# A change to a kernel

A Trainium2 kernel in raw Bass. Each change is traced through the code before it is run; then its result is given, and at the end why.

## The inputs

The reference program's inputs, by name, type and shape:

~~~text
r_dense: float32 [512, 128]
ids: int32 [512, 26]
tbl_0: float32 [12500, 128]
tbl_1: float32 [125000, 128]
tbl_2: float32 [1250, 128]
tbl_3: float32 [12500, 128]
tbl_4: float32 [1000, 128]
tbl_5: float32 [1000, 128]
tbl_6: float32 [1000, 128]
tbl_7: float32 [12500, 128]
tbl_8: float32 [12500, 128]
tbl_9: float32 [1250, 128]
tbl_10: float32 [12500, 128]
tbl_11: float32 [1250, 128]
tbl_12: float32 [1000, 128]
tbl_13: float32 [1250, 128]
tbl_14: float32 [1250, 128]
tbl_15: float32 [1250, 128]
tbl_16: float32 [1000, 128]
tbl_17: float32 [12500, 128]
tbl_18: float32 [1250, 128]
tbl_19: float32 [12500, 128]
tbl_20: float32 [12500, 128]
tbl_21: float32 [1250, 128]
tbl_22: float32 [1250, 128]
tbl_23: float32 [1000, 128]
tbl_24: float32 [1250, 128]
tbl_25: float32 [1250, 128]
W_top1: float32 [479, 512]
b_top1: float32 [512]
W_top2: float32 [512, 256]
b_top2: float32 [256]
W_top3: float32 [256, 1]
~~~

## The kernel

This version passes the check below.

~~~python
from contextlib import ExitStack
import concourse.bass as bass
from concourse import mybir
P = 128
BATCH = 512
TILES = BATCH // P
D = 128
SIZES = [12500, 125000, 1250, 12500, 1000, 1000, 1000, 12500, 12500, 1250, 12500, 1250, 1000, 1250, 1250, 1250, 1000,
         12500, 1250, 12500, 12500, 1250, 1250, 1000, 1250, 1250]
FIELDS = len(SIZES)
PLACES = FIELDS + 1
PAD = 32
SAMPLES = 4
H1 = 512
H2 = 256
ONEHOT = [4, 5, 6, 12, 16, 23, 2, 9]
K_OH = len(ONEHOT)
OH_ROWS = 125
OH_CHUNKS = [SIZES[f] // OH_ROWS for f in ONEHOT]
KINDS = sorted(set(OH_CHUNKS))
MOST = max(OH_CHUNKS)
TABLES = 3
HEAD = 2
PARTS = 3
HOTS = 8
ACT_EVERY = 4
MERGED = 4
GATHERED = [f for f in range(FIELDS) if f not in ONEHOT]
PLACE_FIELDS = ONEHOT + GATHERED
FIRST = 1 + K_OH
ROW_TILES = 2
GROUPS = [(a, min(4, PLACES - a)) for a in range(FIRST, PLACES, 4)]
CHUNKS = 4
LOW = FIELDS - 4 * CHUNKS
SHARED = 3
LOW_AT = 4 * SHARED + LOW
QUADS = 4
BLOCKS = H1 // P
BIAS_AT = P - 1
HALVES = 4
QH = P // SAMPLES // HALVES
ACT_SAMPLES = 2
WARM_UP = 24
def timeline():
    steps = [("dense", 0, 0)]
    for i in range(K_OH):
        steps.append(("onehot", 0, i))
        if i >= K_OH - MERGED:
            steps.append(("rows", 0, i - (K_OH - MERGED)))
    steps += [("rows", 0, g) for g in range(MERGED, len(GROUPS))]
    for t in range(TILES - 1):
        steps += [("gram", t, 0), ("gram", t, 1), ("rows", t + 1, 0), ("gram", t, 2), ("gram", t, 3)]
        if t:
            steps += [("layer1", t - 1, 0), ("layer1", t - 1, 1)]
        steps += [("rows", t + 1, g) for g in range(1, len(GROUPS))]
        if t:
            steps += [("layer2", t - 1, 0)]
    t = TILES - 1
    steps += [("gram", t, h) for h in range(HALVES)]
    steps += [("layer1", t - 1, 0), ("layer1", t - 1, 1), ("layer1", t, 0), ("layer2", t - 1, 0), ("layer1", t, 1),
              ("layer2", t, 0)]
    return steps
STEPS = timeline()
def banks_filled(step):
    return sum(kind in ("dense", "onehot", "rows") for kind, _, _ in STEPS[:STEPS.index(step) + 1])
def transposes(step):
    return sum(kind in ("dense", "rows") for kind, _, _ in STEPS[:STEPS.index(step) + 1])
def first_hot(i):
    return sum(OH_CHUNKS[:i])
def split_parts(i, c):
    return 1 if i == 0 and c < HEAD else i + 2
def units_ready(t, u):
    return t + 1 + (u if t == TILES - 1 else 0)
def by_scalar(k):
    return k % ACT_EVERY == ACT_EVERY - 1
def hots_made(k, scalar):
    return sum(by_scalar(x) == scalar for x in range(k + 1))
def dlrm_tower(nc, dense, ids, ids_oh, tbls, w1, w2, b2, w3, out):
    f32, f32r, i32 = mybir.dt.float32, mybir.dt.float32r, mybir.dt.int32
    ALU, ACT = mybir.AluOpType, mybir.ActivationFunctionType
    with ExitStack() as ctx:
        def sb(name, shape, dt=f32):
            return ctx.enter_context(nc.sbuf_tensor(name, shape, dt))
        def pb(name, shape):
            return ctx.enter_context(nc.psum_tensor(name, shape, f32))
        def sem(name):
            return ctx.enter_context(nc.semaphore(name))
        idx = sb("idx", [P, TILES, FIELDS], i32)
        dense_sb = sb("dense_sb", [P, TILES, D])
        rows = sb("rows", [P, ROW_TILES, len(GATHERED), D])
        XT = sb("XT", [P, BATCH, PAD])
        Zt = sb("Zt", [P, CHUNKS, BATCH])
        Zlow = sb("Zlow", [LOW, 2, LOW, P])
        w1_sb = sb("w1_sb", [P, CHUNKS + 1, H1])
        w2_sb = sb("w2_sb", [P, BLOCKS, H2])
        b2_sb = sb("b2_sb", [P, H2])
        w3_sb = sb("w3_sb", [P, H2])
        ident = sb("ident", [P, P])
        h1 = sb("h1", [P, BLOCKS, P])
        h2 = sb("h2", [P, H2])
        h2w = sb("h2w", [P, H2])
        y = sb("y", [P, TILES])
        ids_bc = sb("ids_bc", [OH_ROWS, TABLES, BATCH], i32)
        rownum_i = sb("rownum_i", [OH_ROWS, len(KINDS), MOST], i32)
        rownum = sb("rownum", [OH_ROWS, len(KINDS), MOST])
        minus_row = sb("minus_row", [OH_ROWS, len(KINDS), MOST])
        table = sb("table", [OH_ROWS, TABLES, MOST * D])
        t_hi = sb("t_hi", [OH_ROWS, PARTS, MOST * D], f32r)
        t_lo = sb("t_lo", [OH_ROWS, PARTS, MOST * D], f32r)
        hot = sb("hot", [OH_ROWS, HOTS, BATCH], f32r)
        apart = sb("apart", [OH_ROWS, 2, BATCH])
        tp = pb("tp", [P, 2, BATCH])
        gr = pb("gr", [P, 2, QH, SAMPLES, PAD])
        l1 = pb("l1", [P, BLOCKS, P])
        l2 = pb("l2", [P, 2 * H2])
        idx_in, dense_in, w1_in, w2_in = sem("idx_in"), sem("dense_in"), sem("w1_in"), sem("w2_in")
        ids_in = [sem(f"ids_in{i}") for i in range(K_OH)]
        table_in = [sem(f"table_in{i}") for i in range(K_OH)]
        rows_in = [[sem(f"rows_in{t}_{g}") for g in range(len(GROUPS))] for t in range(TILES)]
        low_in = [sem(f"low_in{t}") for t in range(TILES)]
        y_out = sem("y_out")
        ident_zero, ident_ready, xt_ready, zt_ready = (
            sem("ident_zero"), sem("ident_ready"), sem("xt_ready"), sem("zt_ready"))
        iota_ready, rownum_ready = sem("iota_ready"), sem("rownum_ready")
        hi_ready, lo_ready, apart_ready = sem("hi_ready"), sem("lo_ready"), sem("apart_ready")
        hot_dve, hot_act, hot_used = sem("hot_dve"), sem("hot_act"), sem("hot_used")
        tp_full, tp_empty = sem("tp_full"), sem("tp_empty")
        gram_full, gram_dve, gram_act = sem("gram_full"), sem("gram_dve"), sem("gram_act")
        l1_full, h1_ready, l2_full = sem("l1_full"), sem("h1_ready"), sem("l2_full")
        h2_sum, y_ready = sem("h2_sum"), sem("y_ready")
        def l1_block(t, u):
            if t < TILES - 1:
                return l1[:, u, :]
            return gr[:].rearrange("p h q s n -> p (h q s n)")[:, u * 2 * H2:u * 2 * H2 + P]
        block = ctx.enter_context(nc.Block())
        def low_stars(queue, t, quadrants):
            for g in quadrants:
                queue.dma_start(Zt[32 * g + LOW_AT:32 * g + LOW_AT + LOW, 0:-(-(LOW - g) // 4), t * P:(t + 1) * P],
                                Zlow[:, t % 2, g:LOW:4, :]).then_inc(low_in[t], 16)
        @block.sync
        def _(sp):
            sp.dma_start(idx[:], ids.rearrange("(t p) f -> p t f", p=P)).then_inc(idx_in, 16)
            for i, f in enumerate(ONEHOT):
                n = OH_CHUNKS[i]
                if i >= TABLES:
                    sp.wait_ge(lo_ready, split_parts(i - TABLES, MOST))
                sp.dma_start(table[:, i % TABLES, 0:n * D],
                             tbls[f].rearrange("(p c) d -> p (c d)", c=n)).then_inc(table_in[i], 16)
                if i >= TABLES:
                    sp.wait_ge(hot_used, first_hot(i - TABLES + 1))
                sp.dma_start(ids_bc[:, i % TABLES, :],
                             ids_oh[i:i + 1, :].broadcast_to((OH_ROWS, BATCH))).then_inc(ids_in[i], 16)
                if i == 0:
                    sp.dma_start(dense_sb[:], dense.rearrange("(t p) d -> p t d", p=P)).then_inc(dense_in, 16)
            sp.dma_start(w1_sb[:], w1).then_inc(w1_in, 16)
            sp.dma_start(w2_sb[:], w2.rearrange("(j p) k -> p j k", p=P)).then_inc(w2_in, 16)
            sp.dma_start(b2_sb[:], b2.rearrange("(o k) -> o k", o=1).broadcast_to((P, H2))).then_inc(w2_in, 16)
            sp.dma_start(w3_sb[:], w3.rearrange("k o -> o k").broadcast_to((P, H2))).then_inc(w2_in, 16)
            def result(t):
                sp.wait_ge(y_ready, t + 1)
                with nc.allow_non_contiguous_dma(reason="one value per sample"):
                    sp.dma_start(out[t * P:(t + 1) * P, :], y[:, t:t + 1]).then_inc(y_out, 16)
            for t in range(TILES):
                sp.wait_ge(gram_dve, HALVES * (t + 1))
                sp.wait_ge(gram_act, HALVES * (t + 1))
                low_stars(sp, t, range(QUADS))
                if t:
                    result(t - 1)
            result(TILES - 1)
            sp.wait_ge(y_out, 16 * TILES)
        @block.gpsimd
        def _(pool):
            nc.gpsimd.memset(ident[:], 0.0).then_inc(ident_zero, 1)
            for v, n in enumerate(KINDS):
                nc.gpsimd.iota(rownum_i[:, v, :], pattern=[[1, MOST]], base=0,
                               channel_multiplier=n).then_inc(iota_ready, 1)
            pool.wait_ge(ident_zero, 1)
            nc.gpsimd.affine_select(out=ident[:], in_=ident[:], compare_op=ALU.not_equal, fill=1.0, base=0,
                                    pattern=[[-1, P]], channel_multiplier=1).then_inc(ident_ready, 1)
            pool.wait_ge(idx_in, 16)
            for t in range(TILES):
                for g, (a, n) in enumerate(GROUPS):
                    if t >= ROW_TILES:
                        pool.wait_ge(tp_full, transposes(("rows", t - ROW_TILES, g)))
                    for place in range(a, a + n):
                        f = PLACE_FIELDS[place - 1]
                        nc.gpsimd.indirect_dma_start(
                            rows[:, t % ROW_TILES, place - FIRST, :], None, tbls[f],
                            bass.IndirectOffsetOnAxis(ap=idx[:, t, f:f + 1], axis=0)).then_inc(rows_in[t][g], 16)
        @block.tensor
        def _(pe):
            banks, halves = 0, 0
            def early_part(t, u):
                units, tile = slice(u * P, (u + 1) * P), slice(t * P, (t + 1) * P)
                nc.tensor.matmul(l1_block(t, u), w1_sb[:, CHUNKS, units], XT[:, tile, 0], start=True, stop=False)
                for c in range(SHARED, CHUNKS):
                    nc.tensor.matmul(l1_block(t, u), w1_sb[:, c, units], Zt[:, c, tile], start=False, stop=False)
            pe.wait_ge(ident_ready, 1)
            for _ in range(WARM_UP):
                nc.tensor.transpose(l2[:, 0:P], ident[:], ident[:])
            for kind, t, i in STEPS:
                tile = slice(t * P, (t + 1) * P)
                bank = banks % 2
                if kind in ("dense", "rows", "onehot"):
                    if banks >= 2:
                        pe.wait_ge(tp_empty, banks - 1)
                    banks += 1
                if kind == "dense":
                    pe.wait_ge(dense_in, 16)
                    for j in range(TILES):
                        last = nc.tensor.transpose(tp[:, bank, j * P:(j + 1) * P], dense_sb[:, j, :], ident[:])
                    last.then_inc(tp_full, 1)
                elif kind == "rows":
                    a, n = GROUPS[i]
                    pe.wait_ge(rows_in[t][i], 16 * n)
                    for j in range(n):
                        last = nc.tensor.transpose(tp[:, bank, j * P:(j + 1) * P],
                                                   rows[:, t % ROW_TILES, a + j - FIRST, :], ident[:])
                    last.then_inc(tp_full, 1)
                elif kind == "onehot":
                    n = OH_CHUNKS[i]
                    for c in range(n):
                        k = first_hot(i) + c
                        pe.wait_ge(hi_ready, split_parts(i, c))
                        pe.wait_ge(lo_ready, split_parts(i, c))
                        pe.wait_ge(hot_act if by_scalar(k) else hot_dve, hots_made(k, by_scalar(k)))
                        nc.tensor.matmul(tp[:, bank, :], t_hi[:, i % PARTS, c * D:(c + 1) * D], hot[:, k % HOTS, :],
                                         start=c == 0, stop=False)
                        nc.tensor.matmul(tp[:, bank, :], t_lo[:, i % PARTS, c * D:(c + 1) * D], hot[:, k % HOTS, :],
                                         start=False, stop=c == n - 1).then_inc(hot_used, 1)
                elif kind == "gram":
                    pe.wait_ge(tp_empty, banks_filled(("rows", t, len(GROUPS) - 1)))
                    if halves == 0:
                        pe.wait_ge(xt_ready, 1)
                    if halves >= 2:
                        pe.wait_ge(gram_dve, halves - 1)
                        pe.wait_ge(gram_act, halves - 1)
                    for q in range(QH):
                        b = t * P + SAMPLES * (i * QH + q)
                        last = nc.tensor.matmul(gr[:, halves % 2, q, :, 0:FIELDS],
                                                XT[:, b:b + SAMPLES, :].rearrange("d s n -> d (s n)"),
                                                XT[:, b:b + SAMPLES, 1:PLACES], start=True, stop=True)
                    last.then_inc(gram_full, 1)
                    halves += 1
                elif kind == "layer1" and i == 0:
                    if t == 0:
                        pe.wait_ge(w1_in, 16)
                    elif t < TILES - 1:
                        pe.wait_ge(h1_ready, t)
                    pe.wait_ge(gram_dve, HALVES * (t + 1))
                    pe.wait_ge(gram_act, HALVES * (t + 1))
                    if t == TILES - 1:
                        for u in range(BLOCKS):
                            early_part(t, u)
                elif kind == "layer1":
                    pe.wait_ge(low_in[t], 16 * QUADS)
                    for u in range(BLOCKS):
                        if t < TILES - 1:
                            early_part(t, u)
                        for c in range(SHARED):
                            last = nc.tensor.matmul(l1_block(t, u), w1_sb[:, c, u * P:(u + 1) * P], Zt[:, c, tile],
                                                    start=False, stop=c == SHARED - 1)
                        if t == TILES - 1 or u == BLOCKS - 1:
                            last.then_inc(l1_full, 1)
                elif kind == "layer2":
                    if t == 0:
                        pe.wait_ge(w2_in, 3 * 16)
                    else:
                        pe.wait_ge(h2_sum, t)
                    for u in range(BLOCKS):
                        pe.wait_ge(h1_ready, units_ready(t, u))
                        last = nc.tensor.matmul(l2[:, 0:H2], h1[:, u, :], w2_sb[:, u, :], start=u == 0,
                                                stop=u == BLOCKS - 1)
                    last.then_inc(l2_full, 1)
        def copy_gram(copy, t, h, half, samples):
            for s in samples:
                first = h * QH * SAMPLES + s
                end = first + (QH - 1) * SAMPLES + 1
                for g in range(4):
                    copy(Zt[32 * g:32 * g + PLACES, :, t * P + first:t * P + end:SAMPLES].rearrange("n c q -> n q c"),
                         gr[32 * s:32 * s + PLACES, half, :, s, LOW + g:FIELDS:4])
                last = copy(Zlow[:, t % 2, :, first:end:SAMPLES].rearrange("n m q -> n q m"),
                            gr[32 * s:32 * s + LOW, half, :, s, 0:LOW])
            return last
        @block.scalar
        def _(act):
            banks, halves = 0, 0
            def high_part(i, c0, c1):
                act.wait_ge(table_in[i], 16)
                if i >= PARTS:
                    act.wait_ge(hot_used, first_hot(i - PARTS + 1))
                nc.scalar.copy(t_hi[:, i % PARTS, c0 * D:c1 * D],
                               table[:, i % TABLES, c0 * D:c1 * D]).then_inc(hi_ready, 1)
            def one_hot(i, k):
                made, c = hots_made(k, True), k - first_hot(i)
                act.wait_ge(ids_in[i], 16)
                act.wait_ge(rownum_ready, 2)
                if made > 2:
                    act.wait_ge(hot_act, made - 2)
                nc.scalar.activation(apart[:, made % 2, :], ids_bc[:, i % TABLES, :], ACT.Abs,
                                     bias=minus_row[:, KINDS.index(OH_CHUNKS[i]), c:c + 1]).then_inc(apart_ready, 1)
                act.wait_ge(apart_ready, made)
                if k >= HOTS:
                    act.wait_ge(hot_used, k - HOTS + 1)
                nc.scalar.activation(hot[:, k % HOTS, :], apart[:, made % 2, :], ACT.Relu, bias=1.0,
                                     scale=-1.0).then_inc(hot_act, 1)
            mine = [[k for k in range(first_hot(i), first_hot(i + 1)) if by_scalar(k)] for i in range(K_OH)]
            high_part(0, 0, HEAD)
            high_part(0, HEAD, OH_CHUNKS[0])
            one_hot(0, mine[0][0])
            high_part(1, 0, OH_CHUNKS[1])
            for kind, t, i in STEPS:
                if kind == "onehot":
                    for k in mine[i][1:]:
                        one_hot(i, k)
                    if i + 2 < K_OH:
                        high_part(i + 2, 0, OH_CHUNKS[i + 2])
                    if i + 1 < K_OH:
                        one_hot(i + 1, mine[i + 1][0])
                    act.wait_ge(hot_used, first_hot(i + 1))
                    nc.scalar.copy(XT[:, :, 1 + i], tp[:, banks % 2, :]).then_inc(tp_empty, 1)
                    banks += 1
                elif kind == "gram":
                    if halves == 0:
                        act.wait_ge(zt_ready, 1)
                    if i == 0 and t >= 2:
                        act.wait_ge(low_in[t - 2], 16 * QUADS)
                    act.wait_ge(gram_full, halves + 1)
                    copy_gram(nc.scalar.copy, t, i, halves % 2,
                              range(SAMPLES - ACT_SAMPLES, SAMPLES)).then_inc(gram_act, 1)
                    halves += 1
                elif kind in ("dense", "rows"):
                    act.wait_ge(tp_full, transposes((kind, t, i)))
                    if kind == "dense":
                        nc.scalar.copy(XT[:, :, 0], tp[:, banks % 2, :]).then_inc(tp_empty, 1)
                    else:
                        a, n = GROUPS[i]
                        nc.scalar.copy(
                            XT[:, t * P:(t + 1) * P, a:a + n],
                            tp[:, banks % 2, 0:n * P].rearrange("p (n b) -> p b n", n=n)).then_inc(tp_empty, 1)
                    banks += 1
        @block.vector
        def _(dve):
            halves = 0
            nc.vector.memset(Zt[:], 1.0).then_inc(zt_ready, 1)
            dve.wait_ge(iota_ready, len(KINDS))
            nc.vector.tensor_copy(rownum[:], rownum_i[:]).then_inc(rownum_ready, 1)
            nc.vector.tensor_scalar(minus_row[:], rownum_i[:], -1.0, None, ALU.mult).then_inc(rownum_ready, 1)
            dve.wait_ge(rownum_ready, 2)
            def low_part(i, c0, c1):
                dve.wait_ge(hi_ready, split_parts(i, c0))
                if i >= PARTS:
                    dve.wait_ge(hot_used, first_hot(i - PARTS + 1))
                nc.vector.tensor_tensor(t_lo[:, i % PARTS, c0 * D:c1 * D], table[:, i % TABLES, c0 * D:c1 * D],
                                        t_hi[:, i % PARTS, c0 * D:c1 * D].bitcast(f32),
                                        ALU.subtract).then_inc(lo_ready, 1)
            for kind, t, i in STEPS:
                if kind == "onehot":
                    dve.wait_ge(ids_in[i], 16)
                    for c in range(OH_CHUNKS[i]):
                        if i == 0 and c in (1, HEAD + 1):
                            low_part(0, *((0, HEAD) if c == 1 else (HEAD, OH_CHUNKS[0])))
                        if i + 1 < K_OH and c == OH_CHUNKS[i] // 2 + 1:
                            low_part(i + 1, 0, OH_CHUNKS[i + 1])
                        k = first_hot(i) + c
                        if not by_scalar(k):
                            if k >= HOTS:
                                dve.wait_ge(hot_used, k - HOTS + 1)
                            nc.vector.tensor_scalar(hot[:, k % HOTS, :], ids_bc[:, i % TABLES, :],
                                                    rownum[:, KINDS.index(OH_CHUNKS[i]), c:c + 1], None,
                                                    ALU.is_equal).then_inc(hot_dve, 1)
                    if i == K_OH - 1:
                        nc.vector.memset(XT[:, :, PLACES:PAD], 0.0).then_inc(xt_ready, 1)
                elif kind == "gram":
                    if halves == 0:
                        dve.wait_ge(zt_ready, 1)
                    if i == 0 and t >= 2:
                        dve.wait_ge(low_in[t - 2], 16 * QUADS)
                    dve.wait_ge(gram_full, halves + 1)
                    copy_gram(nc.vector.tensor_copy, t, i, halves % 2,
                              range(SAMPLES - ACT_SAMPLES)).then_inc(gram_dve, 1)
                    halves += 1
                elif kind == "layer1" and i == 1:
                    if t:
                        dve.wait_ge(l2_full, t)
                    if t < TILES - 1:
                        dve.wait_ge(l1_full, t + 1)
                        nc.vector.tensor_scalar(h1[:], l1[:], 0.0, None, ALU.max).then_inc(h1_ready, 1)
                    else:
                        for u in range(BLOCKS):
                            dve.wait_ge(l1_full, units_ready(t, u))
                            nc.vector.tensor_scalar(h1[:, u, :], l1_block(t, u), 0.0, None,
                                                    ALU.max).then_inc(h1_ready, 1)
                elif kind == "layer2":
                    dve.wait_ge(l2_full, t + 1)
                    if t == 0:
                        dve.wait_ge(w2_in, 3 * 16)
                    else:
                        dve.wait_ge(y_ready, t)
                    nc.vector.tensor_tensor(h2[:], l2[:, 0:H2], b2_sb[:], ALU.add).then_inc(h2_sum, 1)
                    dve.wait_ge(h2_sum, t + 1)
                    nc.vector.scalar_tensor_tensor(out=h2w[:], in0=h2[:], scalar=0.0, in1=w3_sb[:], op0=ALU.max,
                                                   op1=ALU.mult, accum_out=y[:, t:t + 1]).then_inc(y_ready, 1)
def kernel(**inputs):
    import numpy as np
    import concourse.bacc as bacc
    from concourse import mybir as mb
    from concourse.bass_utils import run_bass_kernel_spmd as run
    nc = bacc.Bacc("TRN2", target_bir_lowering=False, num_devices=1)
    place_of = {0: 0, **{f + 1: 1 + i for i, f in enumerate(PLACE_FIELDS)}}
    top1 = np.asarray(inputs["W_top1"])
    w1 = np.zeros((P, CHUNKS + 1, H1), top1.dtype)
    pairs = [sorted((place_of[n], place_of[m])) for n in range(PLACES) for m in range(n + 1, PLACES)]
    for row, (n, m) in enumerate(pairs):
        if m > LOW:
            c, g = divmod(m - LOW - 1, 4)
            w1[32 * g + n, c] = top1[row]
        else:
            c, g = divmod(m - 1, 4)
            w1[32 * g + LOW_AT + n, c] = top1[row]
    w1[BIAS_AT, CHUNKS - 1] = np.asarray(inputs["b_top1"])
    w1[:, CHUNKS] = top1[len(pairs):]
    ids = np.asarray(inputs["ids"])
    arrays = {"dense": inputs["r_dense"], "ids": ids, "ids_oh": ids[:, ONEHOT].T, "w1": w1, "w2": inputs["W_top2"],
              "b2": inputs["b_top2"], "w3": inputs["W_top3"]}
    arrays.update({f"tbl_{f}": inputs[f"tbl_{f}"] for f in range(FIELDS)})
    arrays = {n: np.ascontiguousarray(a) for n, a in arrays.items()}
    aps = {n: nc.dram_tensor(n, a.shape, mb.dt.from_np(a.dtype), kind="ExternalInput").ap() for n, a in arrays.items()}
    out = nc.dram_tensor("y_out_dram", (BATCH, 1), mb.dt.float32, kind="ExternalOutput").ap()
    dlrm_tower(nc, aps["dense"], aps["ids"], aps["ids_oh"], [aps[f"tbl_{f}"] for f in range(FIELDS)], aps["w1"],
               aps["w2"], aps["b2"], aps["w3"], out)
    r = run(nc, [arrays], core_ids=[0])
    return r.results[0]["y_out_dram"]
~~~

## The check

Each version is built for the chip and then run in the instruction-level simulator with its race detector on. The run must end, and the outputs must be finite and agree with the reference within bounds. A version can fail by a data race, a semaphore race, a deadlock, NaN or inf, wrong values, a read of memory that it has not written, or a refusal by the build. The simulator fills memory that was never written with NaN and refuses most reads of bytes that still belong to an earlier tile.

## Change 1, to the kernel above

~~~diff
--- before.py
+++ after.py
@@ -24,7 +24,7 @@
 PARTS = 3
 HOTS = 8
 ACT_EVERY = 4
-MERGED = 4
+MERGED = 3
 GATHERED = [f for f in range(FIELDS) if f not in ONEHOT]
 PLACE_FIELDS = ONEHOT + GATHERED
 FIRST = 1 + K_OH
@@ -48,13 +48,20 @@
         if i >= K_OH - MERGED:
             steps.append(("rows", 0, i - (K_OH - MERGED)))
     steps += [("rows", 0, g) for g in range(MERGED, len(GROUPS))]
+    steps += [("rows", 1, 0)]
     for t in range(TILES - 1):
-        steps += [("gram", t, 0), ("gram", t, 1), ("rows", t + 1, 0), ("gram", t, 2), ("gram", t, 3)]
+        last = [("rows", t + 1, g) for g in range(HALVES, len(GROUPS))]
+        for h in range(HALVES):
+            if h == HALVES - 1:
+                if t:
+                    steps += [("layer1", t - 1, 0), ("layer1", t - 1, 1)]
+            if h or t:
+                steps += [("rows", t + 1, h)]
+            if h == HALVES - 1 and not t:
+                steps += last
+            steps += [("gram", t, h)]
         if t:
-            steps += [("layer1", t - 1, 0), ("layer1", t - 1, 1)]
-        steps += [("rows", t + 1, g) for g in range(1, len(GROUPS))]
-        if t:
-            steps += [("layer2", t - 1, 0)]
+            steps += last + [("layer2", t - 1, 0)]
     t = TILES - 1
     steps += [("gram", t, h) for h in range(HALVES)]
     steps += [("layer1", t - 1, 0), ("layer1", t - 1, 1), ("layer1", t, 0), ("layer2", t - 1, 0), ("layer1", t, 1),
~~~

### Trace

1. The diff, hunk by hunk.
 - `MERGED = 4` becomes 3. This moves where `("rows", 0, g)` falls among the one-hot steps, and so the `tp` banks (2), `tp_full` and `tp_empty`.
 - `steps += [("rows", 1, 0)]` is placed before the first gram. It touches `rows` slot 1, a `tp` bank, and XT samples 128 to 255, places 9 to 12.
 - The `for t` loop is rewritten. Gather groups alternate with gram quarters, `layer1` of tile t-1 moves ahead of `("gram", t, 3)`, and `layer2` stays at the end. This touches `gr`, `l1`, `h1`, `Zt`, `Zlow`, `gram_*`, `l1_full`, `h1_ready` and `low_in`.
 - No buffer, shape, operand or engine instruction is new.

2. The lists. `GROUPS` is `range(9, 27, 4)`: (9,4), (13,4), (17,4), (21,4), (25,2), so five groups. `last` holds only g = 4.
 - Head: dense, onehot 0 to 5, rows(0,0), onehot 6, rows(0,1), onehot 7, rows(0,2), rows(0,3), rows(0,4), rows(1,0).
 - t = 0: gram(0,0), rows(1,1), gram(0,1), rows(1,2), gram(0,2), rows(1,3), rows(1,4), gram(0,3).
 - t = 1: rows(2,0), gram(1,0), rows(2,1), gram(1,1), rows(2,2), gram(1,2), layer1(0,0), layer1(0,1), rows(2,3), gram(1,3), rows(2,4), layer2(0).
 - t = 2: the same shape, with rows(3,g), layer1(1) and layer2(1).
 - Does any group appear twice or not at all? Tile 0 has 3 + 2, tile 1 has 1 + 3 + 1, and tiles 2 and 3 have 4 + 1 each. That makes twenty distinct entries, so `STEPS.index` is unambiguous.

3. `tp` banks. PE waits `tp_empty, banks - 1` with `banks` counted before the fill, and so needs the fill two earlier to be emptied.
 - rows(1,0): banks = 14, wait 13, emptied by the copy of rows(0,3).
 - rows(1,1): banks = 15, wait 14, which is rows(0,4).
 - rows(1,4): banks = 18, wait 17, which is rows(1,2).
 - rows(2,0): banks = 19, wait 18, which is rows(1,3).
 - ACT flips its `banks` on the same list and is the only incrementer of `tp_empty`, so both pick the same bank. The two engines are never in one `tp` bank together.

4. `tp_full`. Only dense and rows steps raise it, and `transposes()` counts the same list. rows(0,0) is 2, rows(0,4) is 6, rows(1,0) is 7. One-hot banks are guarded by `act.wait_ge(hot_used, first_hot(i + 1))`. Both counts follow the new order.

5. Could the later rows(0,0) starve a one-hot? PE at rows(0,0) needs `rows_in[0][0]` = 64, and Pool issues that after `idx_in` alone. At onehot 5, ACT's `high_part(7)` waits `hot_used` for first_hot(5) = 40, earned by onehots 0 to 4. `one_hot(6, ...)` takes k = 51 and waits 44, which PE reaches inside onehot 5. Neither needs rows(0,0), so there is no cycle.

6. Does gram(0,0) see complete XT data? It waits `banks_filled(("rows", 0, 4))` = 1 + 8 + 5 = 14 and `xt_ready` 1. rows(1,0), the 15th fill, may still be in copy, but it writes samples 128 to 255 while tile 0 grams read 0 to 127. gram(1,0) waits 19, the copy of rows(1,4). gram(2,0) waits 24 and gram(3,0) waits 29. Every tile's places are written before its first gram.

7. Gather slots. Pool for (2,g) waits `transposes(("rows", 0, g))`, and for (3,g) waits that of (1,g). The increment sits on the last transpose of the group, and matmuls complete in program order, so all the group's reads are over. rows(1,g) precedes PE's first use of tile 3 at t = 2, so Pool's wait is met before PE needs the data.

8. Gram halves. PE at count `halves` waits `gram_dve` and `gram_act` at halves - 1. gram(0,2) waits 1, gram(1,3) waits 6, gram(3,3) waits 14. Each half is 8·4·32 = 1024 fp32, two banks. VectorE reads quadrants 0 and 1, and ScalarE quadrants 2 and 3, of the same bank. By the Trainium skill's PSUM page, different quadrants of a bank may be accessed together. That split is independent of the step order.

9. ACT order against PE. ACT copies rows(1,3) and rows(1,4), then gram(0,3). PE issues the same order, needing for rows(1,4) only the copy of rows(1,2), which lies before gram(0,2) on ACT. At t = 1, ACT copies rows(2,0) before gram(1,0). PE transposes rows(2,0) first as well. No inverted pair exists.

10. The moved layer1(0). PE waits `w1_in` and both gram counts at 4, then `low_in[0]` at 64. Who raises it? SP does, in `low_stars(sp, 0, ...)`, after `gram_dve` and `gram_act` reach 4; the weights queued before need no gram. DVE and ACT reach 4 at gram(0,3), before anything of t = 1. DVE now waits `l1_full, 1` between gram(1,2) and gram(1,3), and PE raises it before gram(1,3). PE's gram(1,3) needs only count 6, already given by gram(1,1). The new interleave does not close on itself.

11. Data of the moved layer. Its reads are `Zt[:, c, tile]` of tile 0 and XT place 0. Meanwhile DVE and ACT may write Zt at tile 1 columns from gram(1,2), which are disjoint. `Zlow[:, 0]` is next written by gram(2,0), after the `low_in[0]` wait on both engines. `Zlow[:, 1]` at gram(3,0) waits `low_in[1]`, raised by SP after count 8, before SP's `result(0)`.

12. `l1`, `h1`, `l2`. layer1(1,0) waits `h1_ready, 1`, so `l1` has been read. DVE's write of `h1` for t = 1 waits `l2_full, 1`, raised by layer2(0) at the end of t = 1, earlier on PE than layer1(1). layer1(2,0) waits 2, and the DVE write waits `l2_full` 2, which layer2(1) raises. `l2` is rewritten only after `h2_sum`. DVE's layer2(1) waits `y_ready` 1 before it rewrites `h2`.

13. SP: after `low_stars` 1 comes `result(0)`, waiting `y_ready` 1 from layer2(0), which needs no later low DMA. After `low_stars` 2 comes `result(1)`, from layer2(1), at the end of t = 2, ahead of tile 3. The tail is unchanged. layer1(3,0) writes `gr` only after gram counts of 16, and `l1_full` reads 3 before it and 4 + u after, as `units_ready` says.

14. Weighing. The riskiest new access is layer1(t-1) ahead of gram(t,3), for both a cycle and a Zt overlap. SP's `wait_ge(gram_dve, HALVES * (t + 1))` before `low_stars` feeds PE's `wait_ge(low_in[t], 16 * QUADS)` from work already done, and the tile columns are disjoint. The early rows(1,0) is closed by `banks_filled` and by separate sample ranges. No fault was found; the version should pass.

Verdict before the run: it passes the check (chance of passing: 95 in 100).

### Result

The version passed the check.

## Why change 1 passed

A near version failed with a data race:

~~~text
RaceCondition: Single-core race (core 0)
READ(XT) without proper synchronization with prior op WRITE(XT) which is Activation instruction #92, but this READ is only synchronized with Activation instructions through #91.
Prior Instruction I-1359 : ACT TensorCopy wait:S[tp_full]>=11 out=[dt.float32@XT_set+4117:[[16384, 128], [32, 128], [1, 4]]] in=[dt.float32@tp_set:[[1024, 128], [1, 128], [128, 4]]]  update:S[tp_empty]++1
[cut]
~~~

From that version to this one:

~~~diff
--- before.py
+++ after.py
@@ -56,8 +56,8 @@
                 if t:
                     steps += [("layer1", t - 1, 0), ("layer1", t - 1, 1)]
-                else:
-                    steps += last
             if h or t:
                 steps += [("rows", t + 1, h)]
+            if h == HALVES - 1 and not t:
+                steps += last
             steps += [("gram", t, h)]
         if t:
~~~

The easiest break is the order of tile 1's gathered groups. PE guards each gram's reads of the gathered places with one wait on the copies into XT, `pe.wait_ge(tp_empty, banks_filled(("rows", t, len(GROUPS) - 1)))`. It counts fills up to group 4, and so covers a tile only if group 4 is that tile's last group in `STEPS`.

At t = 0 the passing version adds `steps += last` after `("rows", t + 1, h)` with h = 3. Tile 1 ends rows(1,3), rows(1,4), and gram(1,0) waits for 1 + 8 + 5 + 5 = 19, all its copies.

The near version added `last` first, giving rows(1,4), rows(1,3). The wait for group 4 becomes 18, and rows(1,3) is fill 19. The message fits: `tp_full>=11` is the eleventh transpose group in that order, 1 + 5 + 3 + rows(1,4) + rows(1,3). Offset 4117 is 128·32 + 21, sample 128, place 21, four places wide: group (21,4). The read is synchronised through Activation instruction #91 and needs #92. The message cuts off the reader; likely it is a gram(1,0) matmul. rows(2,0), just before it, waits only for 18 and does not help.

The deciding rule, a semaphore count covering only the increments ahead of it, comes from the code and the message.

The trace in hindsight. The forecast was right. Step 6 decided it: gram(1,0) waits 19, "the copy of rows(1,4)", with step 2's list placing rows(1,4) after rows(1,3). It did not spell out that the wait depends on group 4 coming last, which is exactly what the near version broke. The simulator pass supports the closures on `tp` banks, `l1`, `h1` and the moved layer1 in that model; the quadrant sharing in step 8 rests on the Trainium skill's PSUM page, and a chip run is not run.

To carry over. When a change reorders steps in a shared schedule, check each wait whose count is taken from one named step: that step must still be the last of all the writes that the reader needs and that no other wait covers.
